# A change to a kernel

A Trainium2 kernel in raw Bass. Each change is traced through the code before it is run; then its result is given, and at the end why.

## The inputs

From the reference program:

~~~python
kernel_name = 'mk_prb_d1_jaxref_r4_5f0852'
~~~

The reference program's inputs, by name, type and shape:

~~~text
L0_attn_x: float32 [4, 512, 1024]
L0_attn_Wq: float32 [1024, 1024]
L0_attn_bq: float32 [1024]
L0_attn_Wk: float32 [1024, 1024]
L0_attn_bk: float32 [1024]
L0_attn_Wv: float32 [1024, 1024]
L0_attn_bv: float32 [1024]
L0_attn_Wo: float32 [1024, 1024]
L0_attn_bo: float32 [1024]
L0_ffn_gate_q: int32 [3584, 1024]
L0_ffn_gate_s: float32 [3584, 8]
L0_ffn_up_q: int32 [3584, 1024]
L0_ffn_up_s: float32 [3584, 8]
L0_ffn_down_q: int32 [1024, 3584]
L0_ffn_down_s: float32 [1024, 28]
~~~

## The kernel

This version passes the check below. Parts that the changes do not touch are left out, as marked.

~~~python
from contextlib import ExitStack
import numpy as np
import concourse.bass as bass
from concourse import mybir
F32 = mybir.dt.float32
F16 = mybir.dt.float16
I32 = mybir.dt.int32
ALU = mybir.AluOpType
ACT = mybir.ActivationFunctionType
AX_X = mybir.AxisListType.X
P = 128
HI, LO = 0, 1
BANK = 512
def build(nc, x_in, Wq, bq, Wk, bk, Wv, bv, Wo, bo, gate_q, gate_s, up_q, up_s, down_q, down_s, out):
    B, S, H = x_in.shape
    T = B * S
    KT = H // P
    DH = 32
    NH = H // DH
    TG = P // DH
    GROUPS = P // TG
    INTER = gate_q.shape[0]
    NI = INTER // P
    TT = T // P
    HALF = T // 2
    CHUNK = T // 4
    CT = CHUNK // P
    EPS = 1e-5
    THRESH = 0.001
    INV_SQRT_D = float(np.float32(1.0 / np.sqrt(DH)))
    W_SCALE = 64.0
    W_UNSCALE = 1.0 / W_SCALE
# ... lines 33 to 35 left out
    ctx_dram = nc.dram_tensor("ctx_scratch", [TT, P, 2, KT, P], F16).ap()
    xt_dram = nc.dram_tensor("xt_scratch", [TT, P, 2, KT, P], F16).ap()
    with ExitStack() as whole:
        def sem(name):
            return whole.enter_context(nc.semaphore(name))
        def sb(stack, name, shape, dt):
            return stack.enter_context(nc.sbuf_tensor(name, shape, dt))
        ident32 = sb(whole, "ident32", [P, P], F32)
        ident16 = sb(whole, "ident16", [P, P], F16)
        bias_o = sb(whole, "bias_o", [P, KT], F32)
        psum = whole.enter_context(nc.psum_tensor("banks", [P, 8, BANK], F32))
# ... lines 47 to 56 left out
                w_rows = sb(s1, "w_rows", [P, 4, H], F32)
            with ExitStack() as s2:
                turned = sb(s2, "turned", [P, 3, P * NH], F16)
                probs_t = sb(s2, "probs_t", [P, GROUPS * P], F16)
                stacks = sb(s2, "stacks", [P, 3, NH, 4 * DH], F16)
                s_c = sb(s2, "s_c", [P, GROUPS, DH], F32)
                p_c = sb(s2, "p_c", [P, GROUPS, DH], F32)
                p_stack = sb(s2, "p_stack", [P, GROUPS, 4, DH], F16)
                ctx_32 = sb(s2, "ctx_32", [P, KT, P], F32)
                ctx_parts = sb(s2, "ctx_parts", [P, 2, KT, P], F16)
        LOWER = 74 * 1024
# ... lines 68 to 97 left out
        w_turned = sem("w_turned")
        w_hi = sem("w_hi")
        w_lo = sem("w_lo")
# ... lines 101 to 108 left out
        xn_ready = sem("xn_ready")
        x_turned = sem("x_turned")
        x_hi = sem("x_hi")
        x_lo = sem("x_lo")
        xt_stored = sem("xt_stored")
        unit_done = sem("unit_done")
        unit_copied = sem("unit_copied")
        unit_hi = sem("unit_hi")
        unit_lo = sem("unit_lo")
        batch_done = sem("batch_done")
        batch_out = [sem("batch_out_act"), sem("batch_out_dve")]
        s_done = sem("s_done")
        s_out = sem("s_out")
        row_max = sem("row_max")
        shifted = sem("shifted")
        exp_done = sem("exp_done")
        mask_done = sem("mask_done")
        sum_done = sem("sum_done")
        recip_done = sem("recip_done")
        norm_done = sem("norm_done")
        p_hi = sem("p_hi")
        p_lo = sem("p_lo")
        pv_done = sem("pv_done")
# ... lines 132 to 159 left out
        tail_added = sem("tail_added")
        res_loaded = [sem(f"res_loaded{k}") for k in range(4)]
        y_stored = sem("y_stored")
        anchors = sem("anchors")
        def anchor(eng):
            eng.sem_inc(anchors, 1)
        block = whole.enter_context(nc.Block())
        GATE, UP, DOWN = 0, 1, 2
        Q, K, V = 0, 1, 2
        STEPS = [["T0"], ["T1"], ["T2"], ["T3"], ["T4"], ["T5"], ["T6", "T7"], ["S0"], ["S1"], ["S2"],
                 ["S3"], ["T8"], ["T9"], ["T10"], ["T11"], ["X"], [], [], [], ["T12"], ["T13", "V0"],
                 ["T14", "V1"], ["T15", "V2"], ["V3"]]
        QUARTERS = len(STEPS)
        STATS_AT, ROOT_AT, NORM_AT, SHIFT_AT, EXP_AT, MASK_AT, DIVIDE_AT, P_AT = 6, 8, 9, 10, 11, 12, 13, 15
        CONTEXT_AT = 2
        LAST_UNITS = (QUARTERS - 2) // 2
        def walk(eng, first, body):
            first()
            body(1)
            with eng.Fori(2, TT - 1) as i:
                body(i)
            body(TT - 1)
            body(TT)
        NEXT_NORM = 18
        def opening(weights, first_x, quarter, next_norm, next_x):
            for w in range(4):
                weights(w)
            first_x()
            for w in range(4, 3 * KT):
                weights(w)
                quarter(w - 4)
                if w == NEXT_NORM:
                    next_norm()
            next_x()
            for s in range(3 * KT - 4, 3 * KT):
                quarter(s)
        def steps_of(i, s):
            for name in STEPS[s]:
                kind, n = name[0], int(name[1:] or 0)
                if kind == "X":
                    if not isinstance(i, int) or i + 1 < TT:
                        yield kind, n
                else:
                    yield kind, n
        def wo_half(part, n2):
            n, k = n2 // 2, 4 * (n2 % 2)
            return wo_t[:, part, k:k + 4, n * P:(n + 1) * P]
        def wo_bank():
            return psum[:, 1, :].rearrange("p (k r) -> p k r", r=P)
        def output_bank(n):
            return n % 2 if n > KT else 0
        def projects(i):
            return not (isinstance(i, int) and i == TT)
        def wait_pos(eng, s, value):
            if not isinstance(value, int) or value > 0:
                eng.wait_ge(s, value)
        BATCH_BANK = 2
        def pair(n):
            return psum[:, 4 + 2 * n:6 + 2 * n, :].rearrange("p b c -> p (b c)")
        X_TURN = 4
        def turn_of(w):
            return w if w < X_TURN else w + 1
        def rows_landed(w):
            return 16 * (w // 4 + 1) + 48 * max(0, w // 4 + 1 - 2 * KT // 4)
        def weight_pair(w):
            n = (4, 6, 2)[turn_of(w) % 3]
            return psum[:, n:n + 2, :].rearrange("p b c -> p (b c)")
        def x_pair(i):
            return pair(1) if isinstance(i, int) and i < 2 else pair(0)
        def batch_bank(m):
            return psum[:, BATCH_BANK + m % 2, :].bitcast(F16)
        def s_pair(k):
            return k % 2
        def v_pair(k):
            return (k + 1) % 2
        def block_copies(j, k, rs, engine_copy, out_sem):
            src = pair(v_pair(k)).rearrange("p (g c) -> p g c", c=P)
            for r in rs:
                for h4 in range(TG):
                    s_ap = src[r * DH:(r + 1) * DH, :, r * DH:(r + 1) * DH]\
                        .rearrange("p g (a h) -> p h a g", h=TG)[:, h4, :, :]
                    d_ap = ctx_32[h4 * DH:(h4 + 1) * DH, :, :]\
                        .rearrange("p a (g r) -> p r a g", r=TG)[:, r, :, 8 * k:8 * k + 8]
                    last = engine_copy(d_ap, s_ap)
            last.then_inc(out_sem, 1)
        def unit_view(u):
            return unit32[:, u % 2, :].rearrange("p (h d) -> p h d", d=DH)
        def stack_view(u, part):
            mat, x0 = u // 2, (u % 2) * (NH // 2)
            places = ((0, 1) if part == HI else (2, 3)) if mat == 0 else ((0, 2) if part == HI else (1, 3))
            return [stacks[:, mat, x0:x0 + NH // 2, n * DH:(n + 1) * DH] for n in places]
        def batch_dest(eng, j, m):
            if m < 8:
                wait_pos(eng, s_done, j * 4)
            else:
                wait_pos(eng, pv_done, j * 4)
            if m >= 12:
                return probs_t[:, (m - 12) * 8 * P:(m - 11) * 8 * P]
            return turned[:, m // 4, :].rearrange("p (t x) -> p t x", x=NH)[:, :, 8 * (m % 4):8 * (m % 4) + 8]
        def batch_source(m):
            return batch_bank(m) if m >= 12 else batch_bank(m).rearrange("p (x t) -> p t x", t=P)
        FIRST_DOWN = 20
        EARLY = 16 - FIRST_DOWN // 2
        def downs(t, idx):
            if idx % 2:
                return
            if idx >= FIRST_DOWN and has_prev(t):
                yield 1, (idx - FIRST_DOWN) // 2
            if idx < FIRST_DOWN and not (isinstance(t, int) and t < 2):
                yield 2, EARLY + idx // 2
        def downs_before(t, idx):
            if idx > FIRST_DOWN:
                return 16 * (t - 1) + (idx - FIRST_DOWN + 1) // 2
            if isinstance(t, int) and t < 2:
                return 0
            return 16 * (t - 2) + (EARLY + (idx + 1) // 2)
        def adds_to(idx):
            return idx - 2 * (1 + idx // 16)
        def has_prev(t):
            return not (isinstance(t, int) and t == 0)
        def has_next(t):
            return not (isinstance(t, int) and t == NI - 1)
        OUT = -1
        LEAD = 11
        TAIL = [(NI - 2, d) for d in range(EARLY, 16)] + [(NI - 1, d) for d in range(LEAD)]
# ... lines 285 to 287 left out
        def by_pool(item):
            return item[1] % 3 == (1 if item[0] == OUT else 0)
        TAIL_FROM = 16 * (NI - 2) + EARLY
        TAIL_POOL = [item for item in TAIL if by_pool(item)]
        TAIL_FAST = [item for item in TAIL if not by_pool(item)]
        def made_by(items, half):
            return 1 + max(n for n, (t, d) in enumerate(items) if t == NI - 1 and d // 8 == half)
        TURN_UP, TURN_DOWN, TURN_GATE = 5, 11, 25
        AFTER_TURN = {(TURN_UP + 1) // 2 + EARLY, (TURN_DOWN + 1) // 2 + EARLY, (TURN_GATE + 1 - FIRST_DOWN) // 2}
        def halves_of(d):
            return (1, 0) if d in AFTER_TURN else (0, 1)
        CONV_DOWN, CONV_GATE, CONV_UP = 7, 21, 27
        LAST_USE = (30, 31, 29)
        def gu_pair(n):
            return psum[:, 2 * n:2 * n + 2, :].rearrange("p b c -> p (b c)")
        def turned_weights(mat, t):
            if mat == DOWN:
                return down_t[:, :, :, :].rearrange("p a k o -> p (a k o)")[:, bass.ds((t % 2) * KT * P, KT * P)]
            return gu_t[:, mat, :, :].rearrange("p k o -> p (k o)")
        h_flat = h_parts.rearrange("p a b c d -> p (a b c d)")
        def h_part(t, half, part):
            return h_flat[:, bass.ds((t % 2) * (4 * HALF) + (half * 2 + part) * HALF, HALF)]
        def tiles(eng, body):
            body(0)
            body(1)
            with eng.Fori(2, NI - 1) as t:
                body(t)
            body(NI - 1)
        @block.tensor
        def _(pe):
            mm, turn = nc.tensor.matmul, nc.tensor.transpose
            pe.wait_ge(const_ready, 2)
            def weights(w):
# ... lines 321 to 328 left out
                for k in range(KT):
                    last = turn(weight_pair(w)[:, k * P:(k + 1) * P], w_rows[:, w % 4, k * P:(k + 1) * P],
                                ident32[:])
                last.then_inc(w_turned, 1)
            def turn_x(i):
                pe.wait_ge(xn_ready, i + 1)
# ... lines 335 to 352 left out
                for k in ks:
                    for n, (wp, xp) in enumerate(((HI, HI), (LO, HI), (HI, LO))):
                        at = (i % 2) * (2 * KT * P) + (xp * KT + k) * P
                        last = mm(psum[:, u % 2, :], xt_tile[:, :, :].rearrange("p a b -> p (a b)")[:, bass.ds(at, P)],
                                  wt[:, u // 2, wp, k, (u % 2) * BANK:(u % 2 + 1) * BANK],
                                  start=(k == 0 and n == 0), stop=(k == KT - 1 and n == 2))
                if s % 4 == 3:
                    last.then_inc(unit_done, 1)
            def batch(j, m):
                if m < 12 and m % 4 == 0:
                    pe.wait_ge(unit_lo, j * 6 + (2 * (m // 4) + 2))
                if m >= 12:
                    pe.wait_ge(p_lo, j * 4 + (m - 12 + 1))
                wait_pos(pe, batch_out[m % 2], j * 8 + m // 2)
                for n in range(8):
                    x = 8 * (m % 4) + n
                    src = stacks[:, m // 4, x, :] if m < 12 else p_stack[:, x, :, :].rearrange("p a b -> p (a b)")
                    last = turn(batch_bank(m)[:, n * P:(n + 1) * P], src, ident16[:])
                last.then_inc(batch_done, 1)
            def scores(j, k):
                if k == 0:
                    pe.wait_ge(batch_out[0], j * 8 + 4)
                    pe.wait_ge(batch_out[1], j * 8 + 4)
                    wait_pos(pe, pv_out[0], j * 4)
                    wait_pos(pe, pv_out[1], j * 4)
                elif k >= 2:
                    pe.wait_ge(s_out, j * 4 + (k - 1))
                for n in range(8):
                    at = (8 * k + n) * P
                    last = mm(pair(s_pair(k))[:, n * P:(n + 1) * P], turned[:, Q, at:at + P],
                              turned[:, K, at:at + P], start=True, stop=True)
                last.then_inc(s_done, 1)
            def head_products(j, k):
                if k == 0:
                    pe.wait_ge(batch_out[0], j * 8 + 6)
                    pe.wait_ge(batch_out[1], j * 8 + 6)
                    pe.wait_ge(s_out, j * 4 + 4)
                elif k == 1:
                    if not isinstance(j, int):
                        pe.wait_ge(x_lo, j + 3)
                        pe.wait_ge(x_hi, j + 3)
                    else:
                        pe.wait_ge(x_lo, min(j + 3, TT))
                        pe.wait_ge(x_hi, min(j + 3, TT))
                else:
                    pe.wait_ge(pv_out[0], j * 4 + (k - 1))
                    pe.wait_ge(pv_out[1], j * 4 + (k - 1))
                pe.wait_ge(batch_out[k % 2], j * 8 + (6 + k // 2 + 1))
                for n in range(8):
                    at = (8 * k + n) * P
                    last = mm(pair(v_pair(k))[:, n * P:(n + 1) * P], turned[:, V, at:at + P],
                              probs_t[:, at:at + P], start=True, stop=True)
                last.then_inc(pv_done, 1)
            def first_quarter(s):
                pe.wait_ge(w_hi, 4 * (s // 4) + 4)
                pe.wait_ge(w_lo, 4 * (s // 4) + 4)
                project(0, s)
            def turn_wo(n2):
                n, half = n2 // 2, n2 % 2
                pe.wait_ge(wo_loaded[n % 2], 16 * (n // 2 + 1))
                if n2 == 0:
                    pe.wait_ge(unit_copied, TT * 6)
                else:
                    pe.wait_ge(wo_hi, n2)
                    pe.wait_ge(wo_lo, n2)
                for k in range(4):
                    last = turn(psum[:, 1, k * P:(k + 1) * P],
                                wo_rows[:, n % 2, (4 * half + k) * P:(4 * half + k + 1) * P], ident32[:])
                last.then_inc(wo_turned, 1)
            def output_unit(n, ks):
# ... lines 423 to 436 left out
                if ks[-1] == KT - 1:
                    last.then_inc(proj_done, 1)
            def tile_2(i):
                for s in range(QUARTERS):
                    if projects(i):
                        project(i, s)
                    else:
                        if s < 2 * KT:
                            turn_wo(s)
                        if s >= 2:
                            output_unit(s // 2 - 1, range(4 * (s % 2), 4 * (s % 2) + 4))
                    for kind, n in steps_of(i, s):
                        if kind == "X":
                            turn_x(i + 1)
                        elif kind == "T":
                            batch(i - 1, n)
                        elif kind == "S":
                            scores(i - 1, n)
                        else:
                            head_products(i - 1, n)
            walk(pe, lambda: opening(weights, lambda: turn_x(0), first_quarter, lambda: None,
                             lambda: turn_x(1)), tile_2)
            def turn_q(mat, t, downs_made):
                pe.wait_ge(q_conv[mat], t + 1)
                wait_pos(pe, down_copied, 2 * downs_made - 1)
                bank = psum[:, 6, :].bitcast(F16)
                for k in range(KT):
                    last = turn(bank[:, k * P:(k + 1) * P], q_16[:, mat, k * P:(k + 1) * P], ident16[:])
                last.then_inc(q_turned[mat], 1)
            for n in range(LAST_UNITS, 4 * KT):
                if n == 4 * KT - 1:
                    pe.wait_ge(pv_out[0], TT * 4)
                    pe.wait_ge(pv_out[1], TT * 4)
                    turn_q(GATE, 0, 0)
                    pe.wait_ge(q_ready[GATE], 1)
# ... lines 472 to 489 left out
            def down_operands(t, d):
                if d == 0:
                    pe.wait_ge(q_ready[DOWN], t + 1)
                if d % 8 == 0:
                    pe.wait_ge(h_lo, t * 2 + (d // 8 + 1))
            def down_half(bank, t, d, c):
                half, ho = d // 8, d % 8
                weights = down_t[:, :, :, :].rearrange("p a k o -> p (a k o)")
                for part in (HI, LO):
                    at = (t % 2) * (4 * HALF) + ((half * 2 + part) * HALF + c * BANK)
                    last = mm(psum[:, bank, :], weights[:, bass.ds((t % 2) * (KT * P) + ho * P, P)],
                              h_flat[:, bass.ds(at, BANK)], start=(part == HI), stop=(part == LO))
                return last
            def down(t, d, n, order, order_before, turned=None):
                down_operands(t, d)
                for c in order:
                    wait_pos(pe, down_copied, 2 * n + (order_before.index(c) - 1))
                    if c == 0 and turned:
                        pe.wait_ge(q_ready[turned[0]], turned[1])
                    down_half(6 + c, t, d, c).then_inc(down_done, 1)
            pe.wait_ge(proj_out, 4 * KT)
# ... lines 511 to 531 left out
            def turn_out(u, pair_at, done, halves):
                for k in range(KT):
                    last = turn(psum[:, pair_at + k // 4, (k % 4) * P:(k % 4 + 1) * P],
                                acc[:, u // 8, k, (u % 8) * P:(u % 8 + 1) * P], ident32[:])
                    if k == KT - 1 or (halves and k == KT // 2 - 1):
                        last.then_inc(done, 1)
# ... lines 538 to 562 left out
        def _(act):
            run = nc.scalar.activation
            def weights(w):
                act.wait_ge(w_turned, w + 1)
                run(wt[:, w // KT, HI, :, (w % KT) * P:(w % KT + 1) * P],
                    weight_pair(w).rearrange("p (k r) -> p k r", r=P), ACT.Copy,
                    scale=W_SCALE).then_inc(w_hi, 1)
            def root(i):
                act.wait_ge(ln_var, i + 1)
                run(ln_small[:, 3:4], ln_small[:, 2:3], ACT.Sqrt).then_inc(ln_std, 1)
            def x_part(i):
                act.wait_ge(x_turned, i + 1)
                wait_pos(act, xt_stored, i * 16 - 16)
                wait_pos(act, unit_done, i * 6 - 6)
                flat = xt_tile[:, :, :].rearrange("p a b -> p (a b)")
                run(flat[:, bass.ds((i % 2) * (2 * KT * P), KT * P)], x_pair(i), ACT.Copy).then_inc(x_hi, 1)
            def unit_part(i, u):
                act.wait_ge(unit_copied, i * 6 + (u + 1))
                if not isinstance(i, int) or i:
                    act.wait_ge(batch_done, i * 16 + (4 * (u // 2) - 12))
                dst, src = stack_view(u, HI), unit_view(u)
                for n in range(2):
                    last = run(dst[n], src, ACT.Copy)
                last.then_inc(unit_hi, 1)
            def batch_copy(j, m):
                act.wait_ge(batch_done, j * 16 + (m + 1))
                dst = batch_dest(act, j, m)
                run(dst, batch_source(m), ACT.Copy).then_inc(batch_out[0], 1)
            def scores_out(j, k):
                act.wait_ge(s_done, j * 4 + (k + 1))
                if k == 0:
                    wait_pos(act, mask_done, j)
                src = pair(s_pair(k)).rearrange("p (g c) -> p g c", c=P)
                for r in range(TG):
                    last = run(s_c[r * DH:(r + 1) * DH, 8 * k:8 * k + 8, :],
                               src[r * DH:(r + 1) * DH, :, r * DH:(r + 1) * DH], ACT.Copy, scale=INV_SQRT_D)
                last.then_inc(s_out, 1)
            def exponentials(j):
                act.wait_ge(shifted, j + 1)
                run(p_c[:], p_c[:], ACT.Exp).then_inc(exp_done, 1)
            def prob_hi(j, q):
                if q == 0:
                    act.wait_ge(norm_done, j + 1)
                wait_pos(act, batch_done, j * 16 + (q - 3))
                for n in range(2):
                    last = run(p_stack[:, 8 * q:8 * q + 8, n, :], p_c[:, 8 * q:8 * q + 8, :], ACT.Copy)
                last.then_inc(p_hi, 1)
            def context_hi(j):
                act.wait_ge(pv_out[0], j * 4 + 4)
                act.wait_ge(pv_out[1], j * 4 + 4)
                wait_pos(act, ctx_stored, j * 16)
                run(ctx_parts[:, HI, :, :], ctx_32[:], ACT.Copy).then_inc(ctx_hi, 1)
            def head_copies(j, k):
                act.wait_ge(pv_done, j * 4 + (k + 1))
                if k == 0:
                    wait_pos(act, ctx_lo, j)
                block_copies(j, k, (0, 1), lambda d, s: run(d, s, ACT.Copy), pv_out[0])
            def wo_part(n2):
                act.wait_ge(wo_turned, n2 + 1)
                if n2 == 0:
                    act.wait_ge(unit_done, 6 * TT)
                run(wo_half(HI, n2), wo_bank(), ACT.Copy, scale=W_SCALE).then_inc(wo_hi, 1)
            def output_out(n):
                c, ho = n // KT, n % KT
                act.wait_ge(proj_done, n + 1)
                run(acc[:, c // 2, ho, (c % 2) * CHUNK:(c % 2 + 1) * CHUNK], psum[:, output_bank(n), :], ACT.Identity,
                    bias=bias_o[:, ho:ho + 1], scale=W_UNSCALE).then_inc(proj_out, 1)
            def tile_2(i):
                for s in range(QUARTERS):
                    if s == CONTEXT_AT and not (isinstance(i, int) and i == 1):
                        context_hi(i - 2)
                    if not projects(i):
                        if s < 2 * KT:
                            wo_part(s)
                        if s > 2 and s % 2:
                            output_out(s // 2 - 1)
                    for kind, n in steps_of(i, s):
                        if kind == "X":
                            x_part(i + 1)
                        elif kind == "T" and n % 2 == 0:
                            batch_copy(i - 1, n)
                        elif kind == "S":
                            scores_out(i - 1, n)
                        elif kind == "V":
                            head_copies(i - 1, n)
                    if s == ROOT_AT and (not isinstance(i, int) or i + 1 < TT):
                        root(i + 1)
                    if s == EXP_AT:
                        exponentials(i - 1)
                    if s == P_AT:
                        for q in range(4):
                            prob_hi(i - 1, q)
                    if s % 4 == 3 and projects(i):
                        unit_part(i, s // 4)
                if not projects(i):
                    context_hi(i - 1)
            root(0)
            def first_quarter(s):
                if s % 4 == 0 and s:
                    unit_part(0, s // 4 - 1)
                if s == QUARTERS - 1:
                    unit_part(0, 5)
            walk(act, lambda: opening(weights, lambda: x_part(0), first_quarter, lambda: root(1),
                              lambda: x_part(1)), tile_2)
            def conv(mat, t):
                act.wait_ge(q_loaded[mat], t * 16 + 16)
                wait_pos(act, q_turned[mat], t)
                run(q_16[:, mat, :], q_raw[:, mat, :], ACT.Copy).then_inc(q_conv[mat], 1)
            def keep(mat, t):
                act.wait_ge(q_turned[mat], t + 1)
                if mat == GATE:
                    wait_pos(act, gu_done, t * 32 - 16)
                if mat == UP:
                    wait_pos(act, gu_done, t * 32)
                if mat == DOWN:
                    wait_pos(act, down_done, t * 32 - 32)
                run(turned_weights(mat, t), psum[:, 6, :].bitcast(F16), ACT.Copy)\
                    .then_inc(q_ready[mat], 1)
            act.wait_ge(xt_stored, 16 * TT)
            act.wait_ge(ctx_lo, TT)
            for n in range(LAST_UNITS, 4 * KT):
                if n == 4 * KT - 4:
# ... lines 685 to 691 left out
            def first_group(t, mat, half):
                acc_of, scale = (g_acc, gate_scale) if mat == GATE else (u_acc, up_scale)
                act.wait_ge(gu_done, t * 32 + (16 * mat + half + 1))
                if mat == UP:
                    wait_pos(act, h_done, t * 2 + (half - 1))
                else:
                    wait_pos(act, silu_done, t * 2 + (half - 1))
                anchor(act)
                run(acc_of[:, half, :], gu_pair((16 * mat + half) % 3), ACT.Copy,
                    scale=scale[:, :, :].rearrange("p t k -> p (t k)")[:, bass.ds(t * KT, 1)]).then_inc(gu_first, 1)
            def silu(t, half):
                act.wait_ge(gu_added, t * 28 + (12 + half + 1))
                wait_pos(act, h_lo, t * 2 + (half - 1))
                wait_pos(act, h_hi, t * 2 + (half - 1))
                run(h_sb[:, half, :], g_acc[:, half, :], ACT.Silu).then_inc(silu_done, 1)
            def hidden_hi(t, half):
                act.wait_ge(h_done, t * 2 + (half + 1))
                run(h_part(t, half, HI), h_sb[:, half, :], ACT.Copy).then_inc(h_hi, 1)
            def down_copy(t, d, n, order):
                scale = 1.0
                if not (isinstance(t, int) and t == OUT):
                    scale = down_scale[:, :, :].rearrange("p h t -> p (h t)")[:, bass.ds(t + (d % 8) * NI, 1)]
                act.wait_ge(down_added, n + 1)
                buffer = (n if isinstance(n, int) else d) % 2
                for m, c in enumerate(order):
                    act.wait_ge(down_done, 2 * n + (m + 1))
                    anchor(act)
                    run(down_tmp[:, buffer, c * BANK:(c + 1) * BANK], psum[:, 6 + c, :], ACT.Copy, scale=scale)\
                        .then_inc(down_copied, 1)
# ... lines 721 to 750 left out
        def _(dve):
            v = nc.vector
            def layer_stats(i):
                dve.wait_ge(x_loaded, i * 16 + 16)
                for c in range(2):
                    v.bn_stats(stats[:, c, :], x_tile[:, c * 512:(c + 1) * 512]).then_inc(ln_stats, 1)
                dve.wait_ge(ln_stats, i * 2 + 2)
                anchor(dve)
                v.bn_aggr(ln_small[:, 0:2], stats[:, :, :]).then_inc(ln_mv, 1)
                dve.wait_ge(ln_mv, i + 1)
                v.tensor_scalar(ln_small[:, 2:3], ln_small[:, 1:2], EPS, None, ALU.add).then_inc(ln_var, 1)
            def layer_norm(i):
                dve.wait_ge(ln_std, i + 1)
                v.reciprocal(ln_small[:, 4:5], ln_small[:, 3:4]).then_inc(ln_rstd, 1)
                dve.wait_ge(ln_rstd, i + 1)
                v.tensor_scalar(x_tile[:], x_tile[:], ln_small[:, 0:1], ln_small[:, 4:5],
                                ALU.subtract, ALU.mult).then_inc(xn_ready, 1)
            def x_part(i):
                flat = xt_tile[:, :, :].rearrange("p a b -> p (a b)")
                dve.wait_ge(x_hi, i + 1)
                v.tensor_tensor(flat[:, bass.ds((i % 2) * (2 * KT * P) + KT * P, KT * P)], x_pair(i),
                                flat[:, bass.ds((i % 2) * (2 * KT * P), KT * P)], ALU.subtract).then_inc(x_lo, 1)
            def weights(w):
                at = slice((w % KT) * P, (w % KT + 1) * P)
                dve.wait_ge(w_hi, w + 1)
                v.scalar_tensor_tensor(out=wt[:, w // KT, LO, :, at],
                                       in0=weight_pair(w).rearrange("p (k r) -> p k r", r=P), scalar=W_SCALE,
                                       in1=wt[:, w // KT, HI, :, at], op0=ALU.mult,
                                       op1=ALU.subtract).then_inc(w_lo, 1)
            def unit_copy(i, u):
                dve.wait_ge(unit_done, i * 6 + (u + 1))
                wait_pos(dve, unit_lo, i * 6 + (u - 1))
                v.scalar_tensor_tensor(out=unit32[:, u % 2, :], in0=psum[:, u % 2, :], scalar=W_UNSCALE,
                                       in1=bias_qkv[:, u // 2, (u % 2) * BANK:(u % 2 + 1) * BANK],
                                       op0=ALU.mult, op1=ALU.add).then_inc(unit_copied, 1)
            def batch_copy(j, m):
                dve.wait_ge(batch_done, j * 16 + (m + 1))
                dst = batch_dest(dve, j, m)
                v.tensor_copy(dst, batch_source(m)).then_inc(batch_out[1], 1)
            def over_heads(ap):
                return ap.rearrange("p (g a) -> p g a", a=1).broadcast_to((P, GROUPS, DH))
            def softmax_shift(j):
                dve.wait_ge(s_out, j * 4 + 4)
                v.tensor_reduce(sums[:, 0, :], s_c[:], AX_X, ALU.max).then_inc(row_max, 1)
                dve.wait_ge(row_max, j + 1)
                wait_pos(dve, p_lo, j * 4)
                v.tensor_tensor(p_c[:], s_c[:], over_heads(sums[:, 0, :]), ALU.subtract).then_inc(shifted, 1)
            def softmax_mask(j):
                dve.wait_ge(exp_done, j + 1)
                v.scalar_tensor_tensor(out=p_c[:], in0=s_c[:], scalar=THRESH, in1=p_c[:],
                                       op0=ALU.is_gt, op1=ALU.mult).then_inc(mask_done, 1)
                dve.wait_ge(mask_done, j + 1)
                v.tensor_reduce(sums[:, 1, :], p_c[:], AX_X, ALU.add).then_inc(sum_done, 1)
            def softmax_divide(j):
                dve.wait_ge(sum_done, j + 1)
                v.reciprocal(sums[:, 2, :], sums[:, 1, :]).then_inc(recip_done, 1)
                dve.wait_ge(recip_done, j + 1)
                v.tensor_tensor(p_c[:], p_c[:], over_heads(sums[:, 2, :]), ALU.mult).then_inc(norm_done, 1)
            def head_copies(j, k):
                dve.wait_ge(pv_done, j * 4 + (k + 1))
                if k == 0:
                    wait_pos(dve, ctx_lo, j)
                block_copies(j, k, (2, 3), lambda d, s: v.tensor_copy(d, s), pv_out[1])
            def wo_part(n2):
                dve.wait_ge(wo_hi, n2 + 1)
                v.scalar_tensor_tensor(out=wo_half(LO, n2), in0=wo_bank(), scalar=W_SCALE, in1=wo_half(HI, n2),
                                       op0=ALU.mult, op1=ALU.subtract).then_inc(wo_lo, 1)
            def tile_2(i):
                more = not isinstance(i, int) or i + 1 < TT
                for s in range(QUARTERS):
                    if s % 4 == 3 and projects(i):
                        unit_copy(i, s // 4)
                    if not projects(i) and s < 2 * KT:
                        wo_part(s)
                    for kind, n in steps_of(i, s):
                        if kind == "X":
                            x_part(i + 1)
                        elif kind == "T" and n % 2:
                            batch_copy(i - 1, n)
                        elif kind == "V":
                            head_copies(i - 1, n)
                    if s == STATS_AT and more:
                        layer_stats(i + 1)
                    if s == NORM_AT and more:
                        layer_norm(i + 1)
                    if s == SHIFT_AT:
                        softmax_shift(i - 1)
                    if s == MASK_AT:
                        softmax_mask(i - 1)
                    if s == DIVIDE_AT:
                        softmax_divide(i - 1)
            layer_stats(0)
            layer_norm(0)
            def first_quarter(s):
                if s == 4:
                    dve.wait_ge(bias_loaded, 4 * 16)
                    dve.wait_ge(bias_turned, 1)
                if s % 4 == 0 and s:
                    unit_copy(0, s // 4 - 1)
                if s == QUARTERS - 1:
                    unit_copy(0, 5)
            def next_norm():
                layer_stats(1)
                layer_norm(1)
# ... lines 855 to 870 left out
            def hidden(t, half):
                dve.wait_ge(silu_done, t * 2 + (half + 1))
                dve.wait_ge(gu_added, t * 28 + (26 + half + 1))
                v.tensor_tensor(h_sb[:, half, :], h_sb[:, half, :], u_acc[:, half, :], ALU.mult).then_inc(h_done, 1)
            def hidden_lo(t, half):
                dve.wait_ge(h_hi, t * 2 + (half + 1))
                v.tensor_tensor(h_part(t, half, LO), h_sb[:, half, :], h_part(t, half, HI), ALU.subtract)\
                    .then_inc(h_lo, 1)
            def tile(t):
                if has_prev(t):
                    hidden(t - 1, 0)
                    hidden(t - 1, 1)
                for idx in range(32):
                    if idx // 2 % 8:
                        add_group(t, idx)
                    if idx in (16, 17) and has_prev(t):
                        hidden_lo(t - 1, idx - 16)
# ... lines 888 to 906 left out
        def _(pool):
            g = nc.gpsimd
            g.memset(ident32[:], 0.0).then_inc(const_mem, 1)
            g.memset(ident16[:], 0.0).then_inc(const_mem, 1)
            pool.wait_ge(const_mem, 2)
            for m in (ident32, ident16):
# ... lines 913 to 915 left out
            g.tensor_copy(bias_qkv[:, 2, :].rearrange("p (d h) -> p d h", h=NH),
                          unit32[:, :, :].rearrange("p a n -> p (a n)").rearrange("p (h d) -> p d h", d=DH))\
                .then_inc(bias_turned, 1)
            def lo_part(dst, src, hi):
                return g.tensor_tensor(dst, src, hi, ALU.subtract)
            def unit_part(i, u):
                pool.wait_ge(unit_hi, i * 6 + (u + 1))
                src, hi = unit_view(u), stack_view(u, HI)
                for n in range(2):
                    last = lo_part(stack_view(u, LO)[n], src, hi[n])
                last.then_inc(unit_lo, 1)
            def prob_lo(j, q):
                pool.wait_ge(p_hi, j * 4 + (q + 1))
                at = slice(8 * q, 8 * q + 8)
                for n in range(2):
                    last = lo_part(p_stack[:, at, 2 + n, :], p_c[:, at, :], p_stack[:, at, n, :])
                last.then_inc(p_lo, 1)
            def context_lo(j):
                pool.wait_ge(ctx_hi, j + 1)
                lo_part(ctx_parts[:, LO, :, :], ctx_32[:], ctx_parts[:, HI, :, :]).then_inc(ctx_lo, 1)
            def tile_2(i):
                for s in range(QUARTERS):
                    if s == P_AT:
                        for q in range(4):
                            prob_lo(i - 1, q)
                    if s % 4 == 3 and projects(i):
                        unit_part(i, s // 4)
                context_lo(i - 1)
            def first_units():
                for u in range(6):
                    unit_part(0, u)
            walk(pool, first_units, tile_2)
            pool.sem_inc(down_added, 2)
            def add_down(at, half, ho):
                pool.wait_ge(down_copied, at * 2 + 2)
                pool.wait_ge(down_added, at + 1)
                buffer = (at if isinstance(at, int) else 8 * half + ho) % 2
                g.tensor_tensor(acc[:, half, ho, :], acc[:, half, ho, :], down_tmp[:, buffer, :],
                                ALU.add).then_inc(down_added, 1)
# ... lines 955 to 959 left out
            for n, (t, d) in enumerate(TAIL_POOL):
                at = TAIL_FROM + n
                if t == OUT:
                    pool.wait_ge(down_copied, at * 2 + 2)
                    pool.wait_ge(res_loaded[d // 4], 16)
                    g.tensor_tensor(x_res[:, d, :], x_res[:, d, :], down_tmp[:, at % 2, :], ALU.add)\
# ... lines 966 to 969 left out
        def _(sp):
            sp.dma_start(x_tile[:], x_rows[0:P, :]).then_inc(x_loaded, 16)
            def load_w(w):
                if w >= 4:
                    sp.wait_ge(w_turned, w - 3)
                if w < 2 * KT:
                    sp.dma_start(w_rows[:, w % 4, :], (Wq, Wk)[w // KT][(w % KT) * P:(w % KT + 1) * P, :])\
                        .then_inc(w_loaded[w % 4], 16)
                else:
                    by_dim = Wv.rearrange("(h d) k -> d h k", d=DH)
                    for n in range(TG):
                        sp.dma_start(w_rows[n * NH:(n + 1) * NH, w % 4, :], by_dim[(w % KT) * TG + n, :, :])\
                            .then_inc(w_loaded[w % 4], 16)
            def load_x(i):
                sp.wait_ge(x_turned, i)
                sp.dma_start(x_tile[:], x_rows[bass.ds(i * P, P), :]).then_inc(x_loaded, 16)
            def store_xt(i):
                sp.wait_ge(x_lo, i + 1)
                anchor(sp)
                src = xt_tile[:, :, :].rearrange("p a b -> p (a b)")[:, bass.ds((i % 2) * (2 * KT * P), 2 * KT * P)]
                sp.dma_start(xt_dram.rearrange("t p a k c -> t p (a k c)")[bass.ds(i, 1), :, :]
                             .rearrange("t p c -> (t p) c"), src).then_inc(xt_stored, 16)
            for w in range(8):
                load_w(w)
# ... lines 994 to 996 left out
            sp.dma_start(bias_o[:], bo.rearrange("(g p) -> p g", p=P),
                         allow_slow_non_contiguous=True).then_inc(bias_loaded, 16)
            for w in range(8, 3 * KT):
                load_w(w)
                if w == 12:
                    store_xt(0)
                    load_x(1)
            def store_context(j):
                sp.wait_ge(ctx_lo, j + 1)
                anchor(sp)
                sp.dma_start(ctx_dram.rearrange("t p a k c -> t p (a k c)")[bass.ds(j, 1), :, :]
                             .rearrange("t p c -> (t p) c"),
                             ctx_parts[:, :, :, :].rearrange("p a k c -> p (a k c)")).then_inc(ctx_stored, 16)
            def load_context(c):
                sp.dma_start(ctx_t[c % 2].rearrange("p t a k c -> p t (a k c)"),
                             ctx_dram[c * CT:(c + 1) * CT].rearrange("t p a k c -> p t (a k c)"))\
                    .then_inc(ctx_loaded[c % 2], 16)
            def load_wo(n):
                if n >= 2:
                    sp.wait_ge(wo_turned, 2 * (n - 1))
                sp.dma_start(wo_rows[:, n % 2, :], Wo[n * P:(n + 1) * P, :]).then_inc(wo_loaded[n % 2], 16)
            def tile_2(i):
                if not isinstance(i, int) or i + 1 < TT:
                    load_x(i + 1)
                    store_xt(i + 1)
                if not projects(i):
                    for n in range(2, KT):
                        load_wo(n)
                    sp.wait_ge(unit_done, 6 * TT)
                    load_context(1)
                if isinstance(i, int) and i == TT - 1:
                    sp.wait_ge(unit_done, 6 * (TT - 1) + 2)
                    load_wo(0)
                    load_wo(1)
                    sp.wait_ge(ctx_stored, 16 * 2 * CT)
                    load_context(0)
                store_context(i - 1)
            walk(sp, lambda: store_xt(1), tile_2)
            sp.wait_ge(ctx_stored, 16 * TT)
            sp.wait_ge(xt_stored, 16 * TT)
            sp.wait_ge(pv_done, 4 * TT)
            for dst, s_in in ((gate_scale, gate_s), (up_scale, up_s)):
                sp.dma_start(dst[:], s_in.rearrange("(t p) g -> p t g", p=P)).then_inc(scales_loaded, 16)
            sp.dma_start(down_scale[:], down_s.rearrange("(h p) t -> p h t", p=P)).then_inc(scales_loaded, 16)
            for c in range(4):
                if c < 2:
                    sp.wait_ge(proj_done, KT * (c + 1))
# ... lines 1044 to 1048 left out
            def load_q(mat, t):
                wait_pos(sp, q_conv[mat], t)
                anchor(sp)
                if mat == DOWN:
                    sp.dma_start(q_raw[:, DOWN, :].rearrange("p (h i) -> p h i", i=P),
                                 down_q[:, bass.ds(t * P, P)].rearrange("(h p) i -> p h i", p=P))\
                        .then_inc(q_loaded[mat], 16)
                else:
                    src = gate_q if mat == GATE else up_q
                    sp.dma_start(q_raw[:, mat, :], src[bass.ds(t * P, P), :]).then_inc(q_loaded[mat], 16)
            for mat in (GATE, UP, DOWN):
                load_q(mat, 0)
# ... lines 1061 to 1068 left out
            for u in range(TT):
# ... lines 1070 to 1073 left out
                sp.dma_start(out_rows[u * P:(u + 1) * P, :], x_res[:, u, :]).then_inc(y_stored, 16)
            sp.wait_ge(y_stored, 16 * TT)
_INS = ["L0_attn_x", "L0_attn_Wq", "L0_attn_bq", "L0_attn_Wk", "L0_attn_bk", "L0_attn_Wv", "L0_attn_bv",
        "L0_attn_Wo", "L0_attn_bo", "L0_ffn_gate_q", "L0_ffn_gate_s", "L0_ffn_up_q", "L0_ffn_up_s",
        "L0_ffn_down_q", "L0_ffn_down_s"]
_OUTS = [((4, 512, 1024), "float32")]
def kernel(**inputs):
# ... lines 1081 to 1086 left out
    for name in _INS:
        a = _np.ascontiguousarray(inputs[name])
        arrays[f"in_{name}_dram"] = a
        args.append(nc.dram_tensor(f"in_{name}_dram", a.shape, _mybir.dt.from_np(a.dtype), kind="ExternalInput").ap())
    for i, (shape, dtype) in enumerate(_OUTS):
        dt = _mybir.dt.from_np(_np.dtype(dtype))
        args.append(nc.dram_tensor(f"out_{i}_dram", shape, dt, kind="ExternalOutput").ap())
# ... lines 1094 to 1098 left out
~~~

## The check

Each version is built for the chip and then run in the instruction-level simulator with its race detector on. The run must end, and the outputs must be finite and agree with the reference within bounds. A version can fail by a data race, a semaphore race, a deadlock, NaN or inf, wrong values, a read of memory that it has not written, or a refusal by the build. The simulator fills memory that was never written with NaN and refuses most reads of bytes that still belong to an earlier tile.

## Change 1, to the kernel above

~~~diff
--- before.py
+++ after.py
@@ -115,6 +115,8 @@
         unit_copied = sem("unit_copied")
         unit_hi = sem("unit_hi")
         unit_lo = sem("unit_lo")
+        k_turned = sem("k_turned")
+        p_turned = [sem(f"p_turned{k}") for k in range(4)]
         batch_done = sem("batch_done")
         batch_out = [sem("batch_out_act"), sem("batch_out_dve")]
         s_done = sem("s_done")
@@ -166,11 +168,10 @@
         block = whole.enter_context(nc.Block())
         GATE, UP, DOWN = 0, 1, 2
         Q, K, V = 0, 1, 2
-        STEPS = [["T0"], ["T1"], ["T2"], ["T3"], ["T4"], ["T5"], ["T6", "T7"], ["S0"], ["S1"], ["S2"],
-                 ["S3"], ["T8"], ["T9"], ["T10"], ["T11"], ["X"], [], [], [], ["T12"], ["T13", "V0"],
-                 ["T14", "V1"], ["T15", "V2"], ["V3"]]
+        STEPS = [["T0"], ["T1"], ["T2"], ["T3"], [], ["S0"], ["S1"], ["S2"], ["S3"], ["T4"], ["T5"], ["T6"],
+                 ["T7"], [], ["X"], [], [], [], [], ["V0"], ["V1"], ["V2"], ["V3"], []]
         QUARTERS = len(STEPS)
-        STATS_AT, ROOT_AT, NORM_AT, SHIFT_AT, EXP_AT, MASK_AT, DIVIDE_AT, P_AT = 6, 8, 9, 10, 11, 12, 13, 15
+        STATS_AT, ROOT_AT, NORM_AT, SHIFT_AT, EXP_AT, MASK_AT, DIVIDE_AT, P_AT = 4, 6, 7, 8, 9, 10, 11, 13
         CONTEXT_AT = 2
         LAST_UNITS = (QUARTERS - 2) // 2
         def walk(eng, first, body):
@@ -248,16 +249,18 @@
             mat, x0 = u // 2, (u % 2) * (NH // 2)
             places = ((0, 1) if part == HI else (2, 3)) if mat == 0 else ((0, 2) if part == HI else (1, 3))
             return [stacks[:, mat, x0:x0 + NH // 2, n * DH:(n + 1) * DH] for n in places]
+        k_turns = turned[:, K, :].rearrange("p (x t) -> p x t", t=P)
+        def batch_matrix(m):
+            return Q if m < 4 else V
         def batch_dest(eng, j, m):
-            if m < 8:
+            if batch_matrix(m) == Q:
                 wait_pos(eng, s_done, j * 4)
             else:
                 wait_pos(eng, pv_done, j * 4)
-            if m >= 12:
-                return probs_t[:, (m - 12) * 8 * P:(m - 11) * 8 * P]
-            return turned[:, m // 4, :].rearrange("p (t x) -> p t x", x=NH)[:, :, 8 * (m % 4):8 * (m % 4) + 8]
+            return turned[:, batch_matrix(m), :].rearrange("p (t x) -> p t x", x=NH)\
+                [:, :, 8 * (m % 4):8 * (m % 4) + 8]
         def batch_source(m):
-            return batch_bank(m) if m >= 12 else batch_bank(m).rearrange("p (x t) -> p t x", t=P)
+            return batch_bank(m).rearrange("p (x t) -> p t x", t=P)
         FIRST_DOWN = 20
         EARLY = 16 - FIRST_DOWN // 2
         def downs(t, idx):
@@ -359,20 +362,18 @@
                 if s % 4 == 3:
                     last.then_inc(unit_done, 1)
             def batch(j, m):
-                if m < 12 and m % 4 == 0:
-                    pe.wait_ge(unit_lo, j * 6 + (2 * (m // 4) + 2))
-                if m >= 12:
-                    pe.wait_ge(p_lo, j * 4 + (m - 12 + 1))
-                wait_pos(pe, batch_out[m % 2], j * 8 + m // 2)
+                mat = batch_matrix(m)
+                if m % 4 == 0:
+                    pe.wait_ge(unit_lo, j * 6 + (2 * mat + 2))
+                wait_pos(pe, batch_out[m % 2], j * 4 + m // 2)
                 for n in range(8):
-                    x = 8 * (m % 4) + n
-                    src = stacks[:, m // 4, x, :] if m < 12 else p_stack[:, x, :, :].rearrange("p a b -> p (a b)")
-                    last = turn(batch_bank(m)[:, n * P:(n + 1) * P], src, ident16[:])
+                    last = turn(batch_bank(m)[:, n * P:(n + 1) * P], stacks[:, mat, 8 * (m % 4) + n, :], ident16[:])
                 last.then_inc(batch_done, 1)
             def scores(j, k):
                 if k == 0:
-                    pe.wait_ge(batch_out[0], j * 8 + 4)
-                    pe.wait_ge(batch_out[1], j * 8 + 4)
+                    pe.wait_ge(batch_out[0], j * 4 + 2)
+                    pe.wait_ge(batch_out[1], j * 4 + 2)
+                    pe.wait_ge(k_turned, j * 16 + 16)
                     wait_pos(pe, pv_out[0], j * 4)
                     wait_pos(pe, pv_out[1], j * 4)
                 elif k >= 2:
@@ -380,12 +381,12 @@
                 for n in range(8):
                     at = (8 * k + n) * P
                     last = mm(pair(s_pair(k))[:, n * P:(n + 1) * P], turned[:, Q, at:at + P],
-                              turned[:, K, at:at + P], start=True, stop=True)
+                              k_turns[:, :, TG * (8 * k + n):TG * (8 * k + n + 1)], start=True, stop=True)
                 last.then_inc(s_done, 1)
             def head_products(j, k):
                 if k == 0:
-                    pe.wait_ge(batch_out[0], j * 8 + 6)
-                    pe.wait_ge(batch_out[1], j * 8 + 6)
+                    pe.wait_ge(batch_out[0], j * 4 + 4)
+                    pe.wait_ge(batch_out[1], j * 4 + 4)
                     pe.wait_ge(s_out, j * 4 + 4)
                 elif k == 1:
                     if not isinstance(j, int):
@@ -397,7 +398,7 @@
                 else:
                     pe.wait_ge(pv_out[0], j * 4 + (k - 1))
                     pe.wait_ge(pv_out[1], j * 4 + (k - 1))
-                pe.wait_ge(batch_out[k % 2], j * 8 + (6 + k // 2 + 1))
+                pe.wait_ge(p_turned[k], j * 16 + 16)
                 for n in range(8):
                     at = (8 * k + n) * P
                     last = mm(pair(v_pair(k))[:, n * P:(n + 1) * P], turned[:, V, at:at + P],
@@ -578,24 +579,26 @@
                 run(flat[:, bass.ds((i % 2) * (2 * KT * P), KT * P)], x_pair(i), ACT.Copy).then_inc(x_hi, 1)
             def unit_part(i, u):
                 act.wait_ge(unit_copied, i * 6 + (u + 1))
-                if not isinstance(i, int) or i:
-                    act.wait_ge(batch_done, i * 16 + (4 * (u // 2) - 12))
+                if u // 2 == K:
+                    wait_pos(act, k_turned, i * 16)
+                elif not isinstance(i, int) or i:
+                    act.wait_ge(batch_done, i * 8 + (2 * (u // 2) - 4))
                 dst, src = stack_view(u, HI), unit_view(u)
                 for n in range(2):
                     last = run(dst[n], src, ACT.Copy)
                 last.then_inc(unit_hi, 1)
             def batch_copy(j, m):
-                act.wait_ge(batch_done, j * 16 + (m + 1))
+                act.wait_ge(batch_done, j * 8 + (m + 1))
                 dst = batch_dest(act, j, m)
                 run(dst, batch_source(m), ACT.Copy).then_inc(batch_out[0], 1)
             def scores_out(j, k):
                 act.wait_ge(s_done, j * 4 + (k + 1))
                 if k == 0:
                     wait_pos(act, mask_done, j)
-                src = pair(s_pair(k)).rearrange("p (g c) -> p g c", c=P)
+                src = pair(s_pair(k)).rearrange("p (g h r) -> p g r h", r=TG, h=NH)
                 for r in range(TG):
                     last = run(s_c[r * DH:(r + 1) * DH, 8 * k:8 * k + 8, :],
-                               src[r * DH:(r + 1) * DH, :, r * DH:(r + 1) * DH], ACT.Copy, scale=INV_SQRT_D)
+                               src[r * DH:(r + 1) * DH, :, r, :], ACT.Copy, scale=INV_SQRT_D)
                 last.then_inc(s_out, 1)
             def exponentials(j):
                 act.wait_ge(shifted, j + 1)
@@ -603,7 +606,7 @@
             def prob_hi(j, q):
                 if q == 0:
                     act.wait_ge(norm_done, j + 1)
-                wait_pos(act, batch_done, j * 16 + (q - 3))
+                wait_pos(act, p_turned[q], j * 16)
                 for n in range(2):
                     last = run(p_stack[:, 8 * q:8 * q + 8, n, :], p_c[:, 8 * q:8 * q + 8, :], ACT.Copy)
                 last.then_inc(p_hi, 1)
@@ -784,7 +787,7 @@
                                        in1=bias_qkv[:, u // 2, (u % 2) * BANK:(u % 2 + 1) * BANK],
                                        op0=ALU.mult, op1=ALU.add).then_inc(unit_copied, 1)
             def batch_copy(j, m):
-                dve.wait_ge(batch_done, j * 16 + (m + 1))
+                dve.wait_ge(batch_done, j * 8 + (m + 1))
                 dst = batch_dest(dve, j, m)
                 v.tensor_copy(dst, batch_source(m)).then_inc(batch_out[1], 1)
             def over_heads(ap):
@@ -1007,6 +1010,23 @@
                 sp.dma_start(ctx_dram.rearrange("t p a k c -> t p (a k c)")[bass.ds(j, 1), :, :]
                              .rearrange("t p c -> (t p) c"),
                              ctx_parts[:, :, :, :].rearrange("p a k c -> p (a k c)")).then_inc(ctx_stored, 16)
+            def turn_k(i):
+                sp.wait_ge(unit_lo, i * 6 + (2 * K + 2))
+                anchor(sp)
+                wait_pos(sp, s_done, i * 4)
+                anchor(sp)
+                sp.dma_start_transpose(k_turns, stacks[:, K, :, :].rearrange("p x c -> p (x c)"))\
+                    .then_inc(k_turned, 16)
+            def turn_probs(j, q):
+                sp.wait_ge(p_lo, j * 4 + (q + 1))
+                if q == 0:
+                    anchor(sp)
+                    wait_pos(sp, pv_done, j * 4)
+                anchor(sp)
+                at = slice(8 * q, 8 * q + 8)
+                sp.dma_start_transpose(probs_t[:, :].rearrange("p (g c) -> p g c", c=P)[:, at, :],
+                                       p_stack[:, at, :, :].rearrange("p g n h -> p (g n h)"))\
+                    .then_inc(p_turned[q], 16)
             def load_context(c):
                 sp.dma_start(ctx_t[c % 2].rearrange("p t a k c -> p t (a k c)"),
                              ctx_dram[c * CT:(c + 1) * CT].rearrange("t p a k c -> p t (a k c)"))\
@@ -1018,7 +1038,14 @@
             def tile_2(i):
                 if not isinstance(i, int) or i + 1 < TT:
                     load_x(i + 1)
+                if not isinstance(i, int) or i > 1:
+                    store_context(i - 2)
+                if not isinstance(i, int) or i + 1 < TT:
                     store_xt(i + 1)
+                for q in range(4):
+                    turn_probs(i - 1, q)
+                if projects(i):
+                    turn_k(i)
                 if not projects(i):
                     for n in range(2, KT):
                         load_wo(n)
@@ -1030,8 +1057,11 @@
                     load_wo(1)
                     sp.wait_ge(ctx_stored, 16 * 2 * CT)
                     load_context(0)
-                store_context(i - 1)
-            walk(sp, lambda: store_xt(1), tile_2)
+            def first_tile():
+                turn_k(0)
+                store_xt(1)
+            walk(sp, first_tile, tile_2)
+            store_context(TT - 1)
             sp.wait_ge(ctx_stored, 16 * TT)
             sp.wait_ge(xt_stored, 16 * TT)
             sp.wait_ge(pv_done, 4 * TT)
~~~

### Trace

1. The diff, hunk by hunk.
 - Semaphores: adds `k_turned` and `p_turned[0..3]`.
 - STEPS: drops T8..T15, moves S0..S3 to s=5..8, T4..T7 to s=9..12, X to s=14, V0..V3 to s=19..22; shifts the `*_AT` constants.
 - Batch helpers: adds `k_turns`, a view of `turned[:, K, :]`, and `batch_matrix`; only Q and V are turned on the tensor engine, through banks 2 and 3.
 - PE `batch`, `scores`, `head_products`: counts go from 16 batches per tile to 8, with waits on the new semaphores; the K operand becomes [P, 32, 4].
 - ACT `unit_part`, `batch_copy`, `scores_out`, `prob_hi`: new counts, and a new PSUM view "p (g h r) -> p g r h".
 - DVE `batch_copy`: new count.
 - SP: adds `turn_k` and `turn_probs`; reorders `tile_2`; `store_context` moves one tile later, with `store_context(TT - 1)` after the walk.

2. Sizes. Shape (4, 512, 1024) gives T=2048, TT=16, KT=8, NH=32, TG=4, GROUPS=32, CT=4, QUARTERS=24.

3. Does the new K layout still yield the same scores? The transpose puts K as (x t). `k_turns[:, :, TG*g:TG*g+4]` gives columns h*4+r, while Q rows remain r*32+x. `scores_out` reads "p g r h" at `[r*DH:(r+1)*DH, :, r, :]`, which is [32, 8, 32] and matches `s_c`. Probabilities: 8 groups of 128 columns land at `probs_t[:, at, :]`, the same places that batches 12..15 filled. The indices agree.

4. Are the transposes legal? The operands are F16, with 128 partitions and an SBUF destination, and SP issues them; the Trainium skill's DMA page requires an HWDGE issuer, 2-byte data and a partition count that is a multiple of 16. All of them are on SP, so no second transposing stream exists. The skill does not say how the builder checks a three-dimensional destination; nothing printed contradicts it.

5. Batch counts. For j=3, m=6: `wait_pos(pe, batch_out[0], 3*4+3)` = 15, which is 12 from earlier tiles plus m=0,2,4, so bank 2 is free. `scores` needs j*4+2 on each semaphore (m=0..3), and `head_products` needs j*4+4. `unit_part` for Q waits `batch_done` i*8-4, which is tile i-1's first four; for V it waits i*8. These hold.

6. Can K data be overwritten early? `unit_part(i, 2)` waits `k_turned` i*16, so turn_k(0..i-1) have finished. `turn_k(i)` waits `s_done` i*4 before writing `turned` K, and unit_lo 6i+4 covers units 2 and 3, with Pool itself behind `unit_hi`. scores(i-1) waited for k_turned 16i, so two increments never overlap. Ordered.

7. Can p_stack or probs_t race? `prob_hi` waits `p_turned[q]` j*16 and Pool follows `p_hi`. `turn_probs(j,0)` waits `pv_done` j*4, and q=1..3 follow on the same sequencer. Each q has its own semaphore. Ordered.

8. Steady-state order on SP, middle trip i=8. load_x(9) needs x_turned 8, which is already passed. store_context(6) needs ctx_lo 7, which follows ACT's context_hi(6) at s=2. store_xt(9) needs X at s=14. turn_probs(7, q) needs p_lo at s=13. turn_k(8) needs unit 3 at s=15. PE first needs those transposes at V0 (s=19) and at the next tile's S0. No cycle appears here.

9. First trip. `turn_k(0)` waits unit_lo 4. Opening makes units 0..3 by quarter 16, and ACT's unit_part(0,2) skips its K wait since i*16=0. store_xt(1) then follows x_part(1). In tile_2(1), `i > 1` is false, so no context is stored; i=2 stores context 0. The last stores are 14 in tile_2(16) and 15 after the walk, so each context is stored once. It clears.

10. Last trip, i=16. `projects(16)` is false. The SP order is `store_context(14)`, then `turn_probs(15, 0..3)`, and only then `for n in range(2, KT): load_wo(n)`. Before the change no wait on p_lo stood before those loads. Can PE reach the scores of tile 15 without load_wo(2)?
 PE at each s below 16 runs `turn_wo(s)` first and that step's names last.
 s=0..3: n = 0,0,1,1, needing `wo_loaded[0]` 16 and `wo_loaded[1]` 16, supplied by load_wo(0) and load_wo(1) in tile_2(15). T0..T3 go through.
 s=4: `turn_wo(4)` has n=2 and executes `pe.wait_ge(wo_loaded[n % 2], 16 * (n // 2 + 1))`, that is wo_loaded[0] >= 32. The only printed increments come from `load_wo`, and load_wo(2) is the second one on that semaphore.

11. What SP is doing then. store_context(14) needs ctx_lo 15, which ACT's context_hi(14) at s=2 and Pool's context_lo(14) provide, so it passes. Next, turn_probs(15,0) runs `sp.wait_ge(p_lo, 15*4 + 1)` = 61. Pool's prob_lo(15,0) needs p_hi 61; ACT's prob_hi needs norm_done 16; that needs sum_done and exp_done; `softmax_shift(15)` needs s_out 64. Those four copies need scores(15, 0..3), which PE issues at s=5..8, behind turn_wo(4) in program order.

12. Can some other line break the ring? PE waits on SP's load_wo(2); SP waits on Pool's p_lo 61; Pool waits on ACT, ACT on DVE, and these on PE's scores(15). load_wo is called only in SP's `tile_2`, and no earlier call covers n=2. p_lo has a single producer, `prob_lo`, and tile 14 leaves it at 60. Semaphore values are fixed by the counts, so timing cannot help. The ring is closed on every schedule.

13. Remaining places. `load_context(0)` in tile_2(15) waits ctx_stored 128, and contexts 0..13 are already issued by then, so it passes. The hidden body of `turn_x` is not decided here, but its placement at s=14, after S3 and before V1, agrees with `head_products` waiting `x_lo` at k=1.

14. Weighing. Layout, counts and buffer reuse hold in the printed lines. The fault certain on every schedule is in the last tile: SP's Wo loads are placed behind the probability transposes, while PE needs the third Wo row block before the scores that produce those probabilities. The run is expected to stop there with PE on `wo_loaded[0]` and SP on `p_lo`.

Verdict before the run: it deadlocks (chance of passing: 4 in 100).

### Result

The version failed with a data race.

~~~text
RaceCondition: Single-core race (core 0)
WRITE(turned) without proper synchronization with prior op READ(w_rows) which is PE instruction #293, but this WRITE is only synchronized with PE instructions through #272. The current op is SDMA packets on HWDGE queue of SP (qSPDynamicHW) engines 0,1,2,3,4,5,6,7,8,9,10,11,12,13,14,15 (#55 on engine 0).
Prior Instruction I-452 :  PE Matmult wait:S[w_lo]>=20 out=[dt.float32@banks_set+1024:[[4096, 128], [1, 128]]] in=[dt.float32@ident32_set:[[128, 128], [1, 128]], dt.float32@w_rows_set+2048:[[4096, 128], [1, 128]]] start_tensor_calc=True stop_tensor_calc=True is_transpose=True tile_size=(128, 128) tile_position=(0, 0) 
Current Instruction I-7565 :  SP DmaTransposeAnt out=[dt.float16@turned_set+4096:[[12288, 128], [128, 32], [1, 128]]] in=[dt.float16@stacks_set+4096:[[12288, 128], [1, 4096]]] tile_src_rows=16 tile_src_cols=128  update:S[k_turned]+=16
~~~

## Trying a fix

The message pairs a WRITE of `turned` by SP's K transpose, I-7565, with PE #293, a turn reading `w_rows` at 2048. That is slot 2; its `w_lo` wait of 20 and bank 2 identify weights(22). The two tensors evidently share bytes: K's half starts 8 KiB into `turned`, slots 2 and 3 begin 8 KiB into `w_rows`. `turn_k(0)` waits only for `unit_lo` 4. Unit 3 is evacuated after weights(20) on ACT, so order reaches PE #272, the last turn of weights(20); weights 22 and 23 are still open. Formerly PE's own later batches preceded the write. `turn_k(0)` in `first_tile` set this off. The repair needs `w_turned` 24 once, there rather than in every tile. Steps 10 to 12 also found a deadlock: the last Wo loads must precede `turn_probs`.

~~~diff
--- before.py
+++ after.py
@@ -1043,8 +1043,4 @@
                 if not isinstance(i, int) or i + 1 < TT:
                     store_xt(i + 1)
-                for q in range(4):
-                    turn_probs(i - 1, q)
-                if projects(i):
-                    turn_k(i)
                 if not projects(i):
                     for n in range(2, KT):
@@ -1052,4 +1048,8 @@
                     sp.wait_ge(unit_done, 6 * TT)
                     load_context(1)
+                for q in range(4):
+                    turn_probs(i - 1, q)
+                if projects(i):
+                    turn_k(i)
                 if isinstance(i, int) and i == TT - 1:
                     sp.wait_ge(unit_done, 6 * (TT - 1) + 2)
@@ -1059,4 +1059,5 @@
                     load_context(0)
             def first_tile():
+                sp.wait_ge(w_turned, 3 * KT)
                 turn_k(0)
                 store_xt(1)
~~~

`w_turned` reaches 24 at weights(23), which PE issues without needing `k_turned`, so the wait ends and both slots are free. In tile 16, `load_wo(7)` needs `w`o_turned 12, made at s=11, and `load_context(1)` needs finished units; PE first needs `p_turned` at s=19, so no ring remains. The risk is what the race stopped from running: the transposes' values, the strided K operand and left-out waits around `turn_x`. These look consistent, so passing is likelier than not. Chance of passing: 73 in 100.

The patched version passed the check.

The run confirms that the two edits together pass; it does not test either alone, nor was the patched version run on a chip. The patch cures both faults and keeps the DMA transposes. The first K transpose no longer overlaps the last weight turns. "K's half" is the second third of `[P, 3, P * NH]`. Not all the last Wo loads "must precede". Those for n=2 to 6 must, since in tile 16 ACT runs `wo_part(13)`, which needs `load_wo(6)`, before `prob_hi(15, q)`. `load_wo(7)` feeds only `turn_wo(14)` and `turn_wo(15)`, which come later.

## Why change 1 failed

The deciding rule, that a first write into shared bytes must be ordered after their last reader, comes from the message. The Trainium skill's architecture page calls unsynchronised access by independent engines a real hazard, so the result on a chip could be wrong, depending on timing. Before the change, `batch_copy(0, m)` first wrote `turned`, after `batch_done`, which PE raises behind all its weight turns.

The trace in hindsight. Step 9 failed. It said that "`turn_k(0)` waits unit_lo 4" and ended "It clears", looking only for deadlock. Step 6 checked K against earlier tiles, and step 14 declared that buffer reuse holds, which is false for the opening. No step asked whose bytes `turned` held before tile 0. The sibling stacks, `sb(s1, "w_rows", ...)`, and the four quarters by which `opening` runs weights ahead showed the risk; that the bytes are in fact shared comes from the message.

Step 8 also misstates a number: `load_x(9)` waits for `x_turned` 9, not 8.

The deadlock of steps 10 to 12 stands in the printed code, but no run showed it, since the race stopped the run first. The patched version does not have it: the `load_wo` loop now comes before `turn_probs`.

To carry over. When a buffer's first write moves to another queue or behind other waits, check it against the last reads and writes of whatever tensor held those bytes before, counting what the new waits prove. Checking reuse from tile to tile does not cover the first trip.
